# A change to a kernel

A Trainium2 kernel in Tile for eight cores. Each change is traced through the code before it is run; then its result is given, and at the end why.

## The inputs

From the reference program:

~~~python
kernel_name = 'mk_xattn_ffn_d1_seqx_r4_61f9c6'
~~~

The reference program's inputs, by name, type and shape, before any split over the cores:

~~~text
x: bfloat16 [4, 1024, 256]
ctx_1024: bfloat16 [4, 77, 256]
L0_xattn_Wq: bfloat16 [256, 256]
L0_xattn_bq: bfloat16 [256]
L0_xattn_Wk: bfloat16 [256, 256]
L0_xattn_bk: bfloat16 [256]
L0_xattn_Wv: bfloat16 [256, 256]
L0_xattn_bv: bfloat16 [256]
L0_xattn_Wo: bfloat16 [256, 256]
L0_xattn_bo: bfloat16 [256]
L0_ffn_w_fc: bfloat16 [1024, 256]
L0_ffn_b_fc: bfloat16 [1024]
L0_ffn_w_proj: bfloat16 [256, 1024]
L0_ffn_b_proj: bfloat16 [256]
~~~

## The kernel

This version passes the check below.

~~~python
import numpy as np
import ml_dtypes
from concourse import mybir
from concourse.libnrt import PhysicalAddress, get_dma_mask_from_physical, logical_to_physical_core_id
from concourse.kernels.custom_comms.operand import DstId, remote_transfer
DT = mybir.dt
ALU = mybir.AluOpType
ACTF = mybir.ActivationFunctionType
AX = mybir.AxisListType
BF, F16, F32, I32 = DT.bfloat16, DT.float16, DT.float32, DT.int32
GROUPS = [list(range(8))]
NK = 77
GH = [6, 6, 4]
GOFF = [0, 512, 1024]
NT = 11
def tile_info():
    info = []
    for j in range(NT):
        g = min(j // 4, 2)
        c = j * 128 - GOFF[g]
        h0 = sum(GH[:g]) + c // NK
        info.append((g, c, min(h0, 13)))
    return info
INFO = tile_info()
def constants():
    p = np.arange(128)
    cb = np.zeros((128, 7, 160), np.float32)
    cb[p, 0, p] = 1.0
    cb[p, 1, 28 + p % 4] = -1.0
    cb[p, 1, 60 + p % 4] = -1.0
    cb[p, 2, 4 + p // 32] = -1.0
    cb[p, 2, 36 + p // 32] = -1.0
    cb[3, 3, :] = 1.0
    cb[4, 4, 64] = 1.0
    cb[5, 5, 64] = 1.0
    cb[2, 6, :] = 1.0
    ch = np.zeros((128, 176), np.float32)
    ch[p, p] = 1.0
    for j, (g, c, hb) in enumerate(INFO):
        f = c + p
        head = np.where(f < GH[g] * NK, sum(GH[:g]) + f // NK, -1)
        for i in range(3):
            ch[:, 128 + 3 * j + i] = head == hb + i
    for hl in range(6):
        ch[:96, 161 + hl] = p[:96] // 16 == hl
    kr = np.zeros((32, 1408), np.float32)
    for g in range(3):
        for hl in range(GH[g]):
            kr[sum(GH[:g]) + hl, GOFF[g] + hl * NK:GOFF[g] + (hl + 1) * NK] = 1.0
    cb = cb.astype(ml_dtypes.bfloat16)
    cc = np.concatenate([cb[:, 0, 0:128], ch.astype(np.float16).view(ml_dtypes.bfloat16)], axis=1)
    return cb[:, 1:7], cc, kr.astype(np.float16)
def input_shard_spec():
    eight = ("core_a", "core_b", "hbm")
    return {
        "x": (("core_a", "core_b"), "hbm", None),
        "ctx_1024": (("core_a", "core_b"), None, None),
        "L0_ffn_w_fc": (eight, None),
        "L0_ffn_b_fc": (eight,),
        "L0_ffn_w_proj": (None, eight),
    }
class Event:
    def __init__(self):
        self.time = None
TUNE = {}
class Thread:
    def __init__(self, gen, prio, ready):
        args = {k: v for k, v in gen.gi_frame.f_locals.items() if isinstance(v, (int, str))}
        self.key = gen.__name__ + "".join(" %s=%s" % kv for kv in sorted(args.items()))
        self.picks = 0
        prio += TUNE.get(self.key, 0)
        self.gen, self.prio, self.ready, self.last = gen, prio, ready, None
        self.req, self.value, self.done = None, None, Event()
class Planner:
    HOP = 180
    SAME = 130
    BIAS = 250
    NEAR = 150
    def __init__(self, banks):
        self.free = {e: 0 for e in ("PE", "DVE", "ACT", "POOL", "SP")}
        self.banks = banks
        self.at = [0] * len(banks)
        self.threads = []
        self.idle = None
    def spawn(self, gen, prio=0, ready=0):
        th = Thread(gen, prio, ready)
        self.threads.append(th)
        self.step(th)
        return th.done
    def step(self, th):
        while True:
            try:
                req = th.gen.send(th.value)
            except StopIteration:
                th.done.time = th.ready
                self.threads.remove(th)
                return
            th.value = None
            if req[0] == "pick":
                th.value = TUNE.get("%s#%d" % (th.key, th.picks), req[1])
                th.picks += 1
            elif req[0] == "free":
                self.at[req[1][1]] = th.ready
            elif req[0] == "set":
                req[1].time = th.ready
            elif req[0] == "delay":
                th.ready += req[1]
            elif req[0] == "at":
                th.ready = max(th.ready, req[1])
            elif req[0] == "spawn":
                th.value = [self.spawn(g, req[1], th.ready) for g in req[2]]
            else:
                th.req = req
                return
    def candidate(self, th):
        kind = th.req[0]
        if kind == "wait":
            if any(e.time is None for e in th.req[1:]):
                return None
            return max([th.ready] + [e.time for e in th.req[1:]])
        if kind == "bank":
            times = [t for t in self.at if t is not None]
            return max(th.ready, min(times)) if times else None
        if kind == "any":
            return self.choose(th)[3]
        return self.start(th, kind)
    def choose(self, th):
        only = TUNE.get("%s#%d" % (th.key, th.picks))
        opts = [(self.start(th, e), e, c) for e, c in th.req[1].items() if only in (None, e)]
        return min((t + c + (self.BIAS if e == "DVE" else 0), e, c, t) for t, e, c in opts)
    def start(self, th, eng):
        lat = 0
        if th.last is not None and not (th.last == eng == "PE"):
            lat = self.SAME if th.last == eng else self.HOP
        return max(th.ready + lat, self.free[eng])
    def run(self):
        while self.threads:
            groups = {}
            for th in self.threads:
                t = self.candidate(th)
                if t is not None:
                    kind = th.req[0]
                    if kind == "any":
                        kind = self.choose(th)[1]
                    groups.setdefault(kind, []).append((t, th.prio, th))
            assert groups, "planner stuck"
            kind = min(groups, key=lambda g: min(c[0] for c in groups[g]))
            first = min(c[0] for c in groups[kind])
            t, _, th = min((c for c in groups[kind] if c[0] <= first + self.NEAR), key=lambda c: (c[1], c[0]))
            kind = th.req[0]
            if kind == "wait":
                th.ready, th.last = t, "X"
            elif kind == "bank":
                k = min((v, i) for i, v in enumerate(self.at) if v is not None)[1]
                self.at[k] = None
                th.ready = t
                th.value = (self.banks[k], k)
            else:
                cost = th.req[1]
                if kind == "any":
                    _, kind, cost, t = self.choose(th)
                    th.value = kind
                    th.picks += 1
                if kind == "PE" and self.idle is not None:
                    self.idle(t - self.free[kind])
                th.ready = t + cost
                self.free[kind] = th.ready
                th.last = kind
            self.step(th)
def kernel(tc, ins, outs):
    nc = tc.nc
    cbn, chn, krn = constants()
    cbd = nc.inline_tensor(cbn, name="cbd")
    chd = nc.inline_tensor(chn, name="chd")
    krd = nc.inline_tensor(krn, name="krd")
    with (
        tc.sbuf_pool(name="const", bufs=1) as cp,
        tc.psum_pool(name="banks", bufs=1) as pp,
        tc.manual_schedule(),
    ):
        body(tc, ins, outs[0], cp, pp, cbd, chd, krd)
def PRIO(stage, i=0):
    base = {"norm": -100, "bcol": -95, "Wq": -90, "Wk": -90, "ctx": -85, "query": -80, "key": -70, "max": 0, "exp": 0,
            "maxg": 3, "table": 22, "weights": 15, "Wv": 5, "Wo": 6, "value": 2, "corr": 30, "attend": 1, "ffn": 40}
    step = {"norm": 6, "query": 8, "key": 1}
    return base[stage] + step.get(stage, 10) * i
def body(tc, ins, out, cp, pp, cbd, chd, krd):
    nc = tc.nc
    V, S, P, T, Y = nc.vector, nc.scalar, nc.gpsimd, nc.tensor, nc.sync
    banks = [pp.tile([128, 512], F32, name="bank%d" % i)[:] for i in range(8)]
    pl = Planner(banks[:7])
    ENG = {"DVE": nc.vector, "ACT": nc.scalar, "POOL": nc.gpsimd}
    def copy(e, out_, in_):
        (S.copy if e == "ACT" else ENG[e].tensor_copy)(out_, in_)
    warm = cp.tile([128, 512], BF, name="warm")
    V.memset(warm[:], 0.0)
    def idle(gap):
        for _ in range(int((gap - 150) // 260)):
            T.matmul(banks[7][:, 0:256], warm[:, 0:128], warm[:, 0:256], start=True, stop=True)
    def bc(ap2, k):
        return ap2.unsqueeze(2).to_broadcast([ap2.shape[0], ap2.shape[1], k])
    def vw(bank, dt, n):
        ap = bank[0]
        if dt != F32:
            ap = ap.bitcast(dt)
        return ap[:, 0:n]
    def tile(shape, dt, name):
        return cp.tile(shape, dt, name=name)
    cb = tile([128, 6, 160], BF, "cb")
    cc = tile([128, 304], BF, "cc")
    xt = [tile([128, 2, 256], BF, "xt%d" % h) for h in range(2)]
    ctxn = tile([NK, 256], BF, "ctxn")
    wraw = tile([128, 512], BF, "wraw")
    wnat = {nm: tile([128, 2, 256], BF, "nat" + nm) for nm in ("Wk", "Wq", "Wv", "Wo")}
    browA = tile([128, 288], BF, "browA")
    browB = tile([128, 256], BF, "browB")
    browC = tile([128, 256], BF, "browC")
    kb = tile([128, 1408], F16, "kb")
    def wload(eng, nm):
        eng.dma_start(out=wnat[nm][:], in_=ins["L0_xattn_" + nm][:, :].rearrange("(m p) k -> p m k", p=128))
    def bload(eng, br, i, key, n):
        eng.dma_start(out=br[i:i + 1, 0:n], in_=ins[key][:].unsqueeze(0))
    V.memset(browA[:], 0.0)
    V.memset(browB[:], 0.0)
    V.memset(browC[:], 0.0)
    xv = ins["x"][:, :, :].rearrange("b (p t) d -> p (b t) d", t=4)
    Y.dma_start(out=xt[0][:], in_=xv[:, 0:2, :])
    S.dma_start(out=xt[1][:], in_=xv[:, 2:4, :])
    P.dma_start(out=ctxn[:], in_=ins["ctx_1024"][:, :, :].rearrange("b s d -> (b s) d"))
    Y.dma_start(out=cc[:], in_=chd[:, :])
    wload(Y, "Wk")
    wload(Y, "Wq")
    bload(P, browA, 0, "L0_xattn_bk", 256)
    bload(P, browA, 1, "L0_xattn_bq", 256)
    Y.dma_start(out=kb[96:128, :], in_=krd[:, :])
    Y.dma_start(out=wraw[:, 0:256], in_=ins["L0_ffn_w_fc"][:, :])
    Y.dma_start(out=wraw[:, 256:512].rearrange("p (m k) -> p m k", m=2),
                in_=ins["L0_ffn_w_proj"][:, :].rearrange("(m p) k -> p m k", p=128))
    wload(Y, "Wv")
    Y.dma_start(out=cb[:], in_=cbd[:, :, :])
    bload(Y, browB, 2, "L0_xattn_bv", 256)
    bload(Y, browB, 3, "L0_xattn_bo", 256)
    wload(Y, "Wo")
    bload(Y, browC, 5, "L0_ffn_b_fc", 128)
    bload(Y, browC, 4, "L0_ffn_b_proj", 256)
    idb = cc[:, 0:128]
    ch = cc[:, 128:304].bitcast(F16)
    idh = ch[:, 0:128]
    vm = ch[:, 128:161].rearrange("p (j i) -> p j i", i=3)
    mk = ch[0:96, 161:167]
    wqT = tile([128, 2, 3, 128], BF, "wqT")
    V.memset(wqT[:], 0.0)
    sel0 = tile([128, 80], BF, "sel0")
    V.memset(sel0[:], 0.0)
    V.memset(sel0[0:1, :], 1.0)
    bcol = tile([128, 3], F32, "bcol")
    V.memset(bcol[:], 0.0)
    nhalf = tile([128, 4], F32, "nhalf")
    V.memset(nhalf[:], -0.5)
    V.memset(kb[0:96, :], 0.0)
    nmx = tile([128, 4, 128], F16, "nmx")
    V.memset(nmx[:], 0.0)
    nmx = [nmx[:, t, :] for t in range(4)]
    call = tile([128, 8, 128], BF, "call")
    cx = [call[:, t, :] for t in range(4)]
    chid = [call[:, 4 + t, :] for t in range(4)]
    cw = tile([128, 64], BF, "cw")
    vb0 = tile([128, 16, 17], F16, "vb0")
    for _ in range(7):
        T.matmul(banks[7], warm[:, 0:128], warm[:], start=True, stop=True)
    pl.free.update(PE=3300, DVE=2500, ACT=2700, POOL=2700, SP=7000)
    pl.idle = idle
    ev = {}
    def E(*key):
        return ev.setdefault(key, Event())
    def pow2c(amax, n, c, name, c0=0, width=64):
        e2 = tile([128, n], I32, name)
        yield ("DVE", 78)
        V.tensor_scalar(e2[:], amax.bitcast(I32), 0x7F800000, None, ALU.bitwise_and)
        e = yield ("any", {"DVE": 85, "POOL": 175 + 6.6 * n})
        ENG[e].tensor_scalar(c[:, 0:64].rearrange("p (r b) -> p r b", r=2)[:, :, c0:c0 + n],
                             e2[:].bitcast(F32).unsqueeze(1).to_broadcast([128, 2, n]), 2.0 ** -126, 24.0, ALU.max, ALU.mult)
    xnT = [tile([128, 2, 128], F16, "xnT%d" % t) for t in range(4)]
    qt = tile([128, 3, 512], F16, "qt")
    def norm1(t):
        yield ("at", 2550 + 400 * (t // 2))
        x = xt[t // 2][:, t % 2, :]
        st = tile([128, 6], F32, "l1st%d" % t)
        mv = tile([128, 2], F32, "l1mv%d" % t)
        rs = tile([128, 1], F32, "l1rs%d" % t)
        yield ("DVE", 331)
        V.bn_stats(st[:], x)
        yield ("DVE", 75)
        V.bn_aggr(mv[:], st[:])
        yield ("DVE", 69)
        V.tensor_scalar(rs[:], mv[:, 1:2], 1e-5, None, ALU.add)
        yield ("POOL", 505)
        P.tensor_tensor(rs[:], rs[:], nhalf[:, 0:1], ALU.pow)
        xn = tile([128, 256], F16, "xn%d" % t)
        yield ("DVE", 256)
        V.tensor_scalar(xn[:], x, mv[:, 0:1], rs[:], ALU.subtract, ALU.mult)
        b = yield ("bank",)
        ps = vw(b, F16, 256).rearrange("p (k r) -> p k r", k=2)
        yield ("PE", 130)
        for k in range(2):
            T.transpose(ps[:, k, :], xn[:, k * 128:(k + 1) * 128], idh)
        e = yield ("any", {"ACT": 264, "DVE": 198})
        copy(e, xnT[t][:], ps[:])
        yield ("free", b)
        yield ("set", E("xn", t))
    wT = {}
    def wtrans(nm, at):
        yield ("at", at)
        b = yield ("bank",)
        ps = vw(b, BF, 512).rearrange("p (k n) -> p k n", k=2)
        yield ("PE", 430 if nm in ("Wk", "Wq") else 260)
        for m in range(2):
            for k in range(2):
                T.transpose(ps[:, k, m * 128:(m + 1) * 128], wnat[nm][:, m, k * 128:(k + 1) * 128], idb)
        if nm == "Wq":
            e = yield ("any", {"ACT": 530, "DVE": 410})
            copy(e, wqT[:, :, 0:2, 0:96], ps[:, :, 0:192].rearrange("p k (g c) -> p k g c", g=2))
            copy(e, wqT[:, :, 2, 0:64], ps[:, :, 192:256])
        else:
            w = tile([128, 2, 256], BF, "T" + nm)
            e = yield ("any", {"ACT": 478, "DVE": 335})
            copy(e, w[:], ps[:])
            wT[nm] = w
        yield ("free", b)
        yield ("set", E(nm))
    ctxT = tile([128, 2, 256], BF, "ctxT")
    def ctxtr():
        yield ("at", 3350)
        b = yield ("bank",)
        ps = vw(b, BF, 2 * (NK + 1)).rearrange("p (k n) -> p k n", k=2)
        yield ("PE", 150)
        for k in range(2):
            T.transpose(ps[:, k, 0:NK], ctxn[:, k * 128:(k + 1) * 128], idb[0:NK, 0:NK])
        e = yield ("any", {"DVE": 370, "ACT": 520})
        for k in range(2):
            copy(e, ctxT[:, k, 0:3 * NK].rearrange("p (r n) -> p r n", r=3), ps[:, k, 0:NK].unsqueeze(1).to_broadcast([128, 3, NK]))
        yield ("free", b)
        yield ("set", E("ctx"))
    def bcols():
        yield ("at", 4300)
        b = yield ("bank",)
        ps = vw(b, F32, 18).rearrange("p (g i) -> p g i", g=3)[0:96]
        yield ("PE", 30)
        for g in range(3):
            T.matmul(ps[:, g, :], browA[:, 96 * g:96 * g + 96], idb[:, 0:6], start=True, stop=True)
        yield ("DVE", 70)
        V.tensor_scalar(bcol[0:96, 0:3], ps[:, :, 1], 0.25, None, ALU.mult)
        yield ("free", b)
        yield ("set", E("bcol"))
    def keys(g):
        yield ("at", 4300)
        yield ("wait", E("Wk"), E("ctx"))
        m = GH[g] * 16
        b = yield ("bank",)
        ps = vw(b, F32, NK)
        yield ("PE", 130)
        for k in range(2):
            T.matmul(ps[0:m, :], wT["Wk"][:, k, 96 * g:96 * g + m], ctxT[:, k, 0:NK], start=k == 0, stop=False)
        T.matmul(ps[0:m, :], browA[:, 96 * g:96 * g + m], sel0[:, 0:NK], start=False, stop=True)
        yield ("DVE", 65 + GH[g] * 81)
        V.tensor_tensor(kb[0:m, GOFF[g]:GOFF[g] + GH[g] * NK].rearrange("p (h k) -> p h k", k=NK),
                             ps[0:m, :].unsqueeze(1).to_broadcast([m, GH[g], NK]), bc(mk[0:m, 0:GH[g]], NK), ALU.mult)
        yield ("free", b)
        yield ("set", E("k", g))
    UNITS = [(0, 1), (1, 2), (2, 4)]
    def query(u, g):
        t0, t1 = UNITS[u]
        yield ("wait", E("Wq"), E("bcol"), *[E("xn", t) for t in range(t0, t1)])
        w = 128 * (t1 - t0)
        b = yield ("bank",)
        ps = vw(b, F32, w)
        yield ("PE", 1.05 * w)
        for t in range(t0, t1):
            for k in range(2):
                T.matmul(ps[:, 128 * (t - t0):128 * (t - t0) + 128], wqT[:, k, g, :], xnT[t][:, k, :], start=k == 0, stop=k == 1)
        e = yield ("any", {"ACT": 145 + 0.833 * w, "DVE": 130 + w})
        if e == "ACT":
            S.activation(qt[:, g, 128 * t0:128 * t1], ps, ACTF.Identity, bias=bcol[:, g:g + 1], scale=0.25)
        else:
            V.tensor_scalar(qt[:, g, 128 * t0:128 * t1], ps, 0.25, bcol[:, g:g + 1], ALU.mult, ALU.add)
        yield ("free", b)
        for t in range(t0, t1):
            yield ("set", E("q", t, g))
    def maxima(t):
        yield ("wait", *[E("max", t, g) for g in range(3)])
        b = yield ("bank",)
        ps = vw(b, F16, 128)
        yield ("PE", 60)
        T.transpose(ps, nmx[t], idh)
        e = yield ("any", {"DVE": 265, "ACT": 370})
        copy(e, qt[96:128, :, t * 128:(t + 1) * 128], ps[96:128, :].unsqueeze(1).to_broadcast([32, 3, 128]))
        yield ("free", b)
        yield ("set", E("m", t))
    def maxg(t, g):
        yield ("wait", E("q", t, g), E("k", g))
        n = GH[g] * NK
        b = yield ("bank",)
        ps = vw(b, F32, n)
        yield ("PE", n * 0.52)
        T.matmul(ps, qt[:, g, t * 128:(t + 1) * 128], kb[:, GOFF[g]:GOFF[g] + n], start=True, stop=True)
        yield ("DVE", 65 + n * 1.04)
        V.tensor_reduce(nmx[t][:, 96 + 6 * g:96 + 6 * g + GH[g]], ps.rearrange("p (h k) -> p h k", k=NK), AX.X, ALU.max, negate=True)
        yield ("free", b)
        yield ("set", E("max", t, g))
    pt = tile([128, NT, 512], F16, "pt")
    def exps(t):
        yield ("wait", E("m", t))
        done = yield ("spawn", PRIO("exp", t), [expq(t, j0) for j0 in range(0, NT, 4)])
        yield ("wait", *done)
        yield ("set", E("e", t))
    def expq(t, j0):
        n = min(4, NT - j0)
        b = yield ("bank",)
        ps = b[0].rearrange("p (j r) -> p j r", j=4)
        yield ("PE", 70 * n)
        for j in range(j0, j0 + n):
            T.matmul(ps[:, j - j0, :], kb[:, 128 * j:128 * j + 128], qt[:, INFO[j][0], 128 * t:128 * t + 128], start=True, stop=True)
        yield ("ACT", 50 + 107 * n)
        S.activation(pt[:, j0:j0 + n, 128 * t:128 * t + 128], ps[:, 0:n, :], ACTF.Exp)
        yield ("free", b)
    def table():
        yield ("wait", *[E("e", t) for t in range(4)])
        yield ("ACT", 1400)
        S.activation(warm[0:1, 510:511], warm[0:1, 511:512], ACTF.Gelu)
        yield ("set", E("table"))
    mine = tile([128, 640], BF, "mine")
    every = tile([128, 8, 640], BF, "every")
    def weights():
        yield ("at", 5300)
        wam = tile([128, 16], F32, "wam")
        yield ("DVE", 602)
        V.tensor_reduce(wam[:], wraw[:].rearrange("p (b k) -> p b k", k=32), AX.X, ALU.max, apply_absolute_value=True)
        yield from pow2c(wam[:], 16, cw, "ew")
        wc = cw[:, 0:16]
        wy = tile([128, 512], BF, "wy")
        wz = tile([128, 512], BF, "wz")
        yield ("POOL", 1000)
        P.tensor_tensor(wy[:].rearrange("p (b k) -> p b k", k=32), wraw[:].rearrange("p (b k) -> p b k", k=32), bc(wc, 32), ALU.add)
        yield ("POOL", 1330)
        P.tensor_tensor(wz[:, 0:256].rearrange("p (b k) -> p b k", k=32), wy[:, 0:256].rearrange("p (b k) -> p b k", k=32),
                        bc(wc[:, 0:8], 32), ALU.subtract)
        for m in range(2):
            P.tensor_tensor(wz[:, 256 + 128 * m:384 + 128 * m].rearrange("p (k b) -> p b k", b=4),
                            wy[:, 256 + 128 * m:384 + 128 * m].rearrange("p (b k) -> p b k", k=32),
                            bc(wc[:, 8 + 4 * m:12 + 4 * m], 32), ALU.subtract)
        b = yield ("bank",)
        ps = vw(b, BF, 512)
        yield ("PE", 260)
        for i in range(4):
            T.transpose(ps[:, i * 128:(i + 1) * 128], wz[:, i * 128:(i + 1) * 128], idb)
        yield ("ACT", 528)
        S.copy(mine[:, 0:256], ps[:, 0:256])
        S.copy(mine[:, 384:640], ps[:, 256:512])
        yield ("free", b)
        yield ("at", 7800)
        b = yield ("bank",)
        ps = vw(b, F32, 128)
        yield ("PE", 200)
        for k in range(2):
            T.matmul(ps, cb[:, 1, 4 - 4 * k:132 - 4 * k], mine[:, 128 * k:128 * k + 128], start=k == 0, stop=False)
        T.matmul(ps, cb[:, 4, 0:128], browC[:, 0:128], start=False, stop=True)
        yield ("ACT", 158)
        S.copy(mine[:, 256:384], ps)
        yield ("DVE", 202)
        V.tensor_tensor(mine[32:64, 256:384], ps[32:64, :], mine[32:64, 256:384], ALU.subtract)
        yield ("free", b)
        yield ("wait", E("entered"))
        yield ("POOL", 150)
        cc = group[1]
        cc.remote_dma_broadcast_einops(every[:], mine[:], remote_sem=cc.sems[0], repeat="R P f -> S P R f")
        cc.wait_inc(cc.sems[0], 16, acquire=[every[:]])
        yield ("delay", 4100)
        yield ("set", E("every"))
    vb = tile([128, NT, 3, 17], F16, "vb")
    def values():
        yield ("at", 6000)
        yield ("POOL", 100)
        group.append(tc.collective(replica_groups=GROUPS, shared_outs=[every[:]] + [r[:] for r in recv], sems=7))
        group.append(group[0].__enter__())
        yield ("set", E("entered"))
        yield ("POOL", 410)
        P.memset(vb0[:], 0.0)
        P.tensor_copy(vb[:, :, :, 16], vm)
        yield ("POOL", 920)
        P.memset(call[:], 0.0)
        P.memset(call[:, :, 64:65], 1.0)
        yield ("wait", E("Wv"), E("ctx"))
        done = yield ("spawn", PRIO("value"), [value(j0, n) for j0, n in ((0, 6), (6, 5))])
        yield ("wait", done[0])
        yield ("POOL", 166)
        P.tensor_copy(vb0[:, 0:3, :], vb[:, 0, :, :])
        yield ("wait", *done)
        yield ("set", E("vb"))
    def value(j0, n):
        b = yield ("bank",)
        ps = vw(b, F32, 288).rearrange("p (j i d) -> p j i d", j=6, i=3)
        yield ("PE", 75 * n)
        for j in range(j0, j0 + n):
            g, c, hb = INFO[j]
            for k in range(2):
                T.matmul(ps[:, j - j0, :, :], ctxT[:, k, c % NK:c % NK + 128], wT["Wv"][:, k, hb * 16:hb * 16 + 48], start=k == 0, stop=False)
            T.matmul(ps[:, j - j0, :, :], cb[:, 5, 0:128], browB[:, hb * 16:hb * 16 + 48], start=False, stop=True)
        yield ("DVE", 370)
        V.tensor_tensor(vb[:, j0:j0 + n, :, 0:16].rearrange("p j i d -> p (j i) d"), ps[:, 0:n].rearrange("p j i d -> p (j i) d"),
                        bc(vm[:, j0:j0 + n, :].rearrange("p j i -> p (j i)"), 16), ALU.mult)
        yield ("free", b)
    sp = tile([128, 256], BF, "sp")
    def corr():
        yield ("wait", E("every"))
        b = yield ("bank",)
        ps = vw(b, F32, 256)
        for k0 in (0, 2, 4, 6):
            yield ("PE", 263)
            for k in (k0, k0 + 1):
                T.matmul(ps, cb[:, 0, 28 - 4 * k:156 - 4 * k], every[:, k, 384:640], start=k == 0, stop=False)
        yield ("PE", 132)
        T.matmul(ps, cb[:, 3, 0:128], browC[:], start=False, stop=True)
        yield ("ACT", 264)
        S.copy(sp[:], ps)
        yield ("DVE", 335)
        V.tensor_tensor(sp[32:64, :], ps[32:64, :], sp[32:64, :], ALU.subtract)
        yield ("free", b)
        yield ("set", E("sp"))
    x1 = [tile([128, 256], F32, "x1%d" % t) for t in range(4)]
    xqT = [tile([128, 3, 128], BF, "xqT%d" % t) for t in range(4)]
    def attend(t):
        def wt(shape, dt, nm):
            return tile(shape, dt, "%s%d" % (nm, t))
        yield ("wait", E("e", t), E("vb"), E("Wo"))
        b = yield ("bank",)
        ps = vw(b, F32, 272).rearrange("p (h d) -> p h d", d=17)
        yield ("PE", 420)
        T.matmul(ps, pt[:, 0, t * 128:(t + 1) * 128], vb0[:], start=True, stop=True)
        for j in range(1, NT):
            hb = INFO[j][2]
            T.matmul(ps[:, hb:hb + 3, :], pt[:, j, t * 128:(t + 1) * 128], vb[:, j, :, :],
                     start=False, stop=True, skip_group_check=True)
        rd = wt([128, 16], F32, "rd")
        yield ("DVE", 165)
        V.reciprocal(rd[:], ps[:, :, 16])
        at = wt([128, 16, 16], F16, "at")
        yield ("DVE", 335)
        V.tensor_tensor(at[:], ps[:, :, 0:16], bc(rd[:], 16), ALU.mult)
        yield ("free", b)
        b = yield ("bank",)
        ps2 = vw(b, F16, 256).rearrange("p (k r) -> p k r", k=2)
        yield ("PE", 132)
        for k in range(2):
            T.transpose(ps2[:, k, :], at[:, 8 * k:8 * k + 8, :].rearrange("p h d -> p (h d)"), idh)
        atT = wt([128, 2, 128], F16, "atT")
        e = yield ("any", {"DVE": 198, "ACT": 264})
        copy(e, atT[:], ps2)
        yield ("free", b)
        b = yield ("bank",)
        ps3 = vw(b, F32, 256)
        yield ("PE", 525)
        T.matmul(ps3, idb, xt[t // 2][:, t % 2, :], start=True, stop=False)
        T.matmul(ps3, cb[:, 2, 0:128], browB[:], start=False, stop=False)
        for k in range(2):
            T.matmul(ps3, atT[:, k, :], wT["Wo"][:, k, :], start=False, stop=k == 1)
        st2 = wt([128, 6], F32, "st2")
        mv2 = wt([128, 2], F32, "mv2")
        rs2 = wt([128, 1], F32, "rs2")
        (kept,) = yield ("spawn", PRIO("attend", t), [keep(t, ps3)])
        yield ("DVE", 331)
        V.bn_stats(st2[:], ps3)
        yield ("spawn", 0, [release(b, kept)])
        yield ("DVE", 75)
        V.bn_aggr(mv2[:], st2[:])
        yield ("DVE", 69)
        V.tensor_scalar(rs2[:], mv2[:, 1:2], 1e-5, None, ALU.add)
        yield ("POOL", 505)
        P.tensor_tensor(rs2[:], rs2[:], nhalf[:, 0:1], ALU.pow)
        xn2 = wt([128, 256], F32, "xn2")
        nm2 = wt([128, 1], F32, "nm2")
        e = yield ("pick", "DVE" if t < 2 else "ACT")
        if e == "DVE":
            yield ("DVE", 323)
            V.tensor_scalar(xn2[:], x1[t][:], mv2[:, 0:1], rs2[:], ALU.subtract, ALU.mult)
        else:
            yield ("DVE", 130)
            V.tensor_scalar(nm2[:], mv2[:, 0:1], rs2[:], -1.0, ALU.mult, ALU.mult)
            yield ("ACT", 493)
            S.activation(xn2[:], x1[t][:], ACTF.Identity, bias=nm2[:], scale=rs2[:])
        xam = wt([128, 8], F32, "xam")
        yield ("DVE", 335)
        V.tensor_reduce(xam[:], xn2[:].rearrange("p (b k) -> p b k", k=32), AX.X, ALU.max, apply_absolute_value=True)
        yield from pow2c(xam[:], 8, cx[t], "ex%d" % t)
        xy = wt([128, 256], BF, "xy")
        e = yield ("any", {"DVE": 335, "POOL": 567})
        ENG[e].tensor_tensor(xy[:].rearrange("p (b k) -> p b k", k=32), xn2[:].rearrange("p (b k) -> p b k", k=32), bc(cx[t][:, 0:8], 32), ALU.add)
        b = yield ("bank",)
        ps4 = vw(b, BF, 384).rearrange("p (k r) -> p k r", k=3)
        yield ("PE", 198)
        T.transpose(ps4[:, 2, :], cx[t], idb)
        for k in range(2):
            T.transpose(ps4[:, k, :], xy[:, k * 128:(k + 1) * 128], idb)
        e = yield ("any", {"DVE": 265, "ACT": 370})
        copy(e, xqT[t][:], ps4)
        yield ("free", b)
        yield ("set", E("xq", t))
    def release(b, kept):
        yield ("wait", kept)
        yield ("free", b)
    def keep(t, ps3):
        e = yield ("any", {"ACT": 264, "DVE": 335})
        copy(e, x1[t][:], ps3)
    ov = out[:, :, :].rearrange("b (h p t) d -> p (b h) (t d)", h=2, t=4)
    def ffn(t):
        yield ("wait", E("xq", t), E("every"), E("table"))
        h = tile([128, 8, 32, 4], F16, "h%d" % t)
        hq = tile([128, 9, 128], BF, "hq%d" % t)
        hy = tile([128, 8, 32, 4], BF, "hy%d" % t)
        ham = tile([128, 32], F32, "ham%d" % t)
        halves = yield ("spawn", PRIO("ffn", t), [hidden(t, n, h, hq, hy, ham) for n in range(2)])
        yield ("wait", halves[0])
        b = yield ("bank",)
        po = vw(b, F32, 256)
        yield ("PE", 525)
        for k in range(4):
            T.matmul(po, hq[:, k, :], every[:, k, 384:640], start=k == 0, stop=False)
        yield ("wait", halves[1], E("sp"))
        yield ("PE", 660)
        for k in range(4, 8):
            T.matmul(po, hq[:, k, :], every[:, k, 384:640], start=False, stop=False)
        T.matmul(po, hq[:, 8, :], sp[:], start=False, stop=True)
        outb = tile([128, 256], BF, "outb%d" % t)
        yield ("DVE", 335)
        V.tensor_tensor(outb[:], po, x1[t][:], ALU.add)
        yield ("free", b)
        yield ("POOL", 200)
        sent.append(t)
        deliver(t, outb, len(sent))
        if len(sent) == 4:
            group[0].__exit__(None, None, None)
    recv = [tile([128, 8, 256], BF, "recv%d" % t) for t in range(4)]
    group = []
    sent = []
    def deliver(t, outb, nth):
        cc = group[1]
        parts = [(1, 4), (4, 6), (6, 8)] if nth == 4 else [(1, 8)]
        sems = cc.sems[nth:nth + len(parts)]
        for arm in tc.SwitchCoreId([mybir.EngineType.Pool, mybir.EngineType.SP], n=256):
            rank = arm.logical % 8
            src = int(arm) % 128
            dst = logical_to_physical_core_id(arm.logical - rank, arm.node_id_4, trn_type="TRN2")
            if rank:
                pa = PhysicalAddress.from_phys(dst, node_id=arm.node_id_4)
                sem = next(m for m, (a, z) in zip(sems, parts) if a <= rank < z)
                cc.remote_dma_fused([remote_transfer(
                    dst_ids=[DstId(rid=pa.rid, pnc=pa.pnc)], dma_engine_mask=get_dma_mask_from_physical(src, dst),
                    remote_sem=sem.sem, src=outb[:], dst=recv[t][:, rank, :])])
            else:
                Y.dma_start(out=ov[:, 0, t * 256:(t + 1) * 256], in_=outb[:])
                for m, (a, z) in zip(sems, parts):
                    members = [logical_to_physical_core_id(arm.logical + r, arm.node_id_4, trn_type="TRN2") for r in range(a, z)]
                    cc.wait_inc(m, sum(bin(get_dma_mask_from_physical(x, src)).count("1") for x in members), acquire=[recv[t][:, a:z, :]])
                    Y.dma_start(out=ov[:, a:z, t * 256:(t + 1) * 256], in_=recv[t][:, a:z, :])
    def hidden(t, n, h, hq, hy, ham):
        cs = slice(4 * n, 4 * n + 4)
        c = chid[t]
        b = yield ("bank",)
        ph = vw(b, F32, 512)
        yield ("PE", 790)
        for k in range(3):
            T.matmul(ph, xqT[t][:, k, :], every[:, cs, k * 128:(k + 1) * 128], start=k == 0, stop=k == 2)
        yield ("ACT", 478)
        S.activation(h[:, cs].rearrange("p c k b -> p c b k"), ph.rearrange("p (c b k) -> p c b k", b=4, k=32), ACTF.Gelu)
        yield ("free", b)
        yield ("DVE", 602)
        src = h[:, cs]
        V.tensor_reduce(ham[:, 16 * n:16 * n + 16].rearrange("p (c b) -> p c b", b=4), src.rearrange("p c k b -> p c b k"),
                        AX.X, ALU.max, apply_absolute_value=True)
        yield from pow2c(ham[:, 16 * n:16 * n + 16], 16, c, "eh%d%d" % (t, n), 16 * n)
        yield ("set", E("c", t, n))
        e = yield ("any", {"DVE": 335, "POOL": 1105})
        ENG[e].tensor_tensor(hy[:, cs], h[:, cs], c[:, 16 * n:16 * n + 16].rearrange("p (c b) -> p c b", b=4).unsqueeze(2).to_broadcast([128, 4, 32, 4]), ALU.add)
        if n == 1:
            yield ("wait", E("c", t, 0))
        parts = [(0, 2), (2, 4 + n)] if (t, n) == (3, 1) else [(0, 4 + n)]
        done = yield ("spawn", PRIO("ffn", t), [turn(t, n, a, z, hq, hy, c) for a, z in parts])
        yield ("wait", *done)
    def turn(t, n, a, z, hq, hy, c):
        b = yield ("bank",)
        pq = vw(b, BF, 640)
        yield ("PE", 66 * (z - a))
        for k in range(a, z):
            T.transpose(pq[:, 128 * k:128 * k + 128], hy[:, 4 * n + k].rearrange("p k b -> p (k b)") if k < 4 else c, idb)
        w = 128 * (z - a)
        e = yield ("any", {"ACT": 50 + 0.833 * w, "DVE": 65 + 0.52 * w})
        copy(e, hq[:, 4 * n + a:4 * n + z, :], pq[:, 128 * a:128 * z].rearrange("p (c k) -> p c k", k=128))
        yield ("free", b)
    for t in range(4):
        pl.spawn(norm1(t), PRIO("norm", t))
    pl.spawn(ctxtr(), PRIO("ctx"))
    pl.spawn(bcols(), PRIO("bcol"))
    pl.spawn(wtrans("Wk", 3500), PRIO("Wk"))
    pl.spawn(wtrans("Wq", 3900), PRIO("Wq"))
    for g in range(3):
        pl.spawn(keys(g), PRIO("key", g))
    for u in range(len(UNITS)):
        for g in range(3):
            pl.spawn(query(u, g), PRIO("query", u))
    for t in range(4):
        for g in range(3):
            pl.spawn(maxg(t, g), PRIO("maxg", t))
        pl.spawn(maxima(t), PRIO("max", t))
        pl.spawn(exps(t), PRIO("exp", t))
    pl.spawn(table(), PRIO("table"))
    pl.spawn(weights(), PRIO("weights"))
    pl.spawn(wtrans("Wv", 7000), PRIO("Wv"))
    pl.spawn(wtrans("Wo", 7400), PRIO("Wo"))
    pl.spawn(values(), PRIO("value"))
    pl.spawn(corr(), PRIO("corr"))
    for t in range(4):
        pl.spawn(attend(t), PRIO("attend", t))
        pl.spawn(ffn(t), PRIO("ffn", t))
    pl.run()
~~~

## The check

Each version is built for the chip and then run in the instruction-level simulator with its race detector on. The run must end, and the outputs must be finite and agree with the reference within bounds. A version can fail by a data race, a semaphore race, a deadlock, NaN or inf, wrong values, a read of memory that it has not written, or a refusal by the build. The simulator fills memory that was never written with NaN and refuses most reads of bytes that still belong to an earlier tile. Tile gives a tile its slot at its first write; tiles of one tag take their slots in the order in which the code first writes them, while other ready work may be reordered; a deadlock over slots is found when the kernel is built.

## Change 1, to the kernel above

~~~diff
--- before.py
+++ after.py
@@ -24,16 +24,15 @@
 INFO = tile_info()
 def constants():
     p = np.arange(128)
-    cb = np.zeros((128, 7, 160), np.float32)
+    cb = np.zeros((128, 6, 160), np.float32)
     cb[p, 0, p] = 1.0
     cb[p, 1, 28 + p % 4] = -1.0
     cb[p, 1, 60 + p % 4] = -1.0
     cb[p, 2, 4 + p // 32] = -1.0
     cb[p, 2, 36 + p // 32] = -1.0
-    cb[3, 3, :] = 1.0
-    cb[4, 4, 64] = 1.0
-    cb[5, 5, 64] = 1.0
-    cb[2, 6, :] = 1.0
+    cb[4, 3, 64] = 1.0
+    cb[5, 4, 64] = 1.0
+    cb[2, 5, :] = 1.0
     ch = np.zeros((128, 176), np.float32)
     ch[p, p] = 1.0
     for j, (g, c, hb) in enumerate(INFO):
@@ -49,7 +48,7 @@
             kr[sum(GH[:g]) + hl, GOFF[g] + hl * NK:GOFF[g] + (hl + 1) * NK] = 1.0
     cb = cb.astype(ml_dtypes.bfloat16)
     cc = np.concatenate([cb[:, 0, 0:128], ch.astype(np.float16).view(ml_dtypes.bfloat16)], axis=1)
-    return cb[:, 1:7], cc, kr.astype(np.float16)
+    return cb[:, 1:6], cc, kr.astype(np.float16)
 def input_shard_spec():
     eight = ("core_a", "core_b", "hbm")
     return {
@@ -206,7 +205,7 @@
         return ap[:, 0:n]
     def tile(shape, dt, name):
         return cp.tile(shape, dt, name=name)
-    cb = tile([128, 6, 160], BF, "cb")
+    cb = tile([128, 5, 160], BF, "cb")
     cc = tile([128, 304], BF, "cc")
     xt = [tile([128, 2, 256], BF, "xt%d" % h) for h in range(2)]
     ctxn = tile([NK, 256], BF, "ctxn")
@@ -215,6 +214,7 @@
     browA = tile([128, 288], BF, "browA")
     browB = tile([128, 256], BF, "browB")
     browC = tile([128, 256], BF, "browC")
+    bob = tile([128, 256], BF, "bob")
     kb = tile([128, 1408], F16, "kb")
     def wload(eng, nm):
         eng.dma_start(out=wnat[nm][:], in_=ins["L0_xattn_" + nm][:, :].rearrange("(m p) k -> p m k", p=128))
@@ -239,7 +239,7 @@
     wload(Y, "Wv")
     Y.dma_start(out=cb[:], in_=cbd[:, :, :])
     bload(Y, browB, 2, "L0_xattn_bv", 256)
-    bload(Y, browB, 3, "L0_xattn_bo", 256)
+    Y.dma_start(out=bob[:], in_=ins["L0_xattn_bo"][:].unsqueeze(0).to_broadcast([128, 256]))
     wload(Y, "Wo")
     bload(Y, browC, 5, "L0_ffn_b_fc", 128)
     bload(Y, browC, 4, "L0_ffn_b_proj", 256)
@@ -265,7 +265,6 @@
     cx = [call[:, t, :] for t in range(4)]
     chid = [call[:, 4 + t, :] for t in range(4)]
     cw = tile([128, 64], BF, "cw")
-    vb0 = tile([128, 16, 17], F16, "vb0")
     for _ in range(7):
         T.matmul(banks[7], warm[:, 0:128], warm[:], start=True, stop=True)
     pl.free.update(PE=3300, DVE=2500, ACT=2700, POOL=2700, SP=7000)
@@ -463,7 +462,7 @@
         yield ("PE", 200)
         for k in range(2):
             T.matmul(ps, cb[:, 1, 4 - 4 * k:132 - 4 * k], mine[:, 128 * k:128 * k + 128], start=k == 0, stop=False)
-        T.matmul(ps, cb[:, 4, 0:128], browC[:, 0:128], start=False, stop=True)
+        T.matmul(ps, cb[:, 3, 0:128], browC[:, 0:128], start=False, stop=True)
         yield ("ACT", 158)
         S.copy(mine[:, 256:384], ps)
         yield ("DVE", 202)
@@ -483,17 +482,13 @@
         group.append(tc.collective(replica_groups=GROUPS, shared_outs=[every[:]] + [r[:] for r in recv], sems=7))
         group.append(group[0].__enter__())
         yield ("set", E("entered"))
-        yield ("POOL", 410)
-        P.memset(vb0[:], 0.0)
+        yield ("POOL", 155)
         P.tensor_copy(vb[:, :, :, 16], vm)
         yield ("POOL", 920)
         P.memset(call[:], 0.0)
         P.memset(call[:, :, 64:65], 1.0)
         yield ("wait", E("Wv"), E("ctx"))
         done = yield ("spawn", PRIO("value"), [value(j0, n) for j0, n in ((0, 6), (6, 5))])
-        yield ("wait", done[0])
-        yield ("POOL", 166)
-        P.tensor_copy(vb0[:, 0:3, :], vb[:, 0, :, :])
         yield ("wait", *done)
         yield ("set", E("vb"))
     def value(j0, n):
@@ -504,7 +499,7 @@
             g, c, hb = INFO[j]
             for k in range(2):
                 T.matmul(ps[:, j - j0, :, :], ctxT[:, k, c % NK:c % NK + 128], wT["Wv"][:, k, hb * 16:hb * 16 + 48], start=k == 0, stop=False)
-            T.matmul(ps[:, j - j0, :, :], cb[:, 5, 0:128], browB[:, hb * 16:hb * 16 + 48], start=False, stop=True)
+            T.matmul(ps[:, j - j0, :, :], cb[:, 4, 0:128], browB[:, hb * 16:hb * 16 + 48], start=False, stop=True)
         yield ("DVE", 370)
         V.tensor_tensor(vb[:, j0:j0 + n, :, 0:16].rearrange("p j i d -> p (j i) d"), ps[:, 0:n].rearrange("p j i d -> p (j i) d"),
                         bc(vm[:, j0:j0 + n, :].rearrange("p j i -> p (j i)"), 16), ALU.mult)
@@ -519,7 +514,7 @@
             for k in (k0, k0 + 1):
                 T.matmul(ps, cb[:, 0, 28 - 4 * k:156 - 4 * k], every[:, k, 384:640], start=k == 0, stop=False)
         yield ("PE", 132)
-        T.matmul(ps, cb[:, 3, 0:128], browC[:], start=False, stop=True)
+        T.matmul(ps, cb[:, 2, 0:128], browC[:], start=False, stop=True)
         yield ("ACT", 264)
         S.copy(sp[:], ps)
         yield ("DVE", 335)
@@ -528,18 +523,24 @@
         yield ("set", E("sp"))
     x1 = [tile([128, 256], F32, "x1%d" % t) for t in range(4)]
     xqT = [tile([128, 3, 128], BF, "xqT%d" % t) for t in range(4)]
+    xb = [tile([128, 2, 256], F16, "xb%d" % h) for h in range(2)]
+    def resid(hf):
+        yield ("at", 7500)
+        yield ("POOL", 1105)
+        P.tensor_tensor(xb[hf][:], xt[hf][:], bob[:].unsqueeze(1).to_broadcast([128, 2, 256]), ALU.add)
+        yield ("set", E("xb", hf))
     def attend(t):
         def wt(shape, dt, nm):
             return tile(shape, dt, "%s%d" % (nm, t))
         yield ("wait", E("e", t), E("vb"), E("Wo"))
         b = yield ("bank",)
         ps = vw(b, F32, 272).rearrange("p (h d) -> p h d", d=17)
-        yield ("PE", 420)
-        T.matmul(ps, pt[:, 0, t * 128:(t + 1) * 128], vb0[:], start=True, stop=True)
-        for j in range(1, NT):
+        yield ("PE", 300)
+        for j in (0, 2, 4, 6, 8, 10, 1, 3, 5, 7, 9):
             hb = INFO[j][2]
-            T.matmul(ps[:, hb:hb + 3, :], pt[:, j, t * 128:(t + 1) * 128], vb[:, j, :, :],
-                     start=False, stop=True, skip_group_check=True)
+            a = 2 if j == NT - 1 else 0
+            T.matmul(ps[:, hb + a:hb + 3, :], pt[:, j, t * 128:(t + 1) * 128], vb[:, j, a:3, :],
+                     start=j % 2 == 0, stop=True, skip_group_check=True)
         rd = wt([128, 16], F32, "rd")
         yield ("DVE", 165)
         V.reciprocal(rd[:], ps[:, :, 16])
@@ -558,9 +559,9 @@
         yield ("free", b)
         b = yield ("bank",)
         ps3 = vw(b, F32, 256)
-        yield ("PE", 525)
-        T.matmul(ps3, idb, xt[t // 2][:, t % 2, :], start=True, stop=False)
-        T.matmul(ps3, cb[:, 2, 0:128], browB[:], start=False, stop=False)
+        yield ("wait", E("xb", t // 2))
+        yield ("PE", 393)
+        T.matmul(ps3, idh, xb[t // 2][:, t % 2, :], start=True, stop=False)
         for k in range(2):
             T.matmul(ps3, atT[:, k, :], wT["Wo"][:, k, :], start=False, stop=k == 1)
         st2 = wt([128, 6], F32, "st2")
@@ -578,6 +579,7 @@
         P.tensor_tensor(rs2[:], rs2[:], nhalf[:, 0:1], ALU.pow)
         xn2 = wt([128, 256], F32, "xn2")
         nm2 = wt([128, 1], F32, "nm2")
+        yield ("wait", kept)
         e = yield ("pick", "DVE" if t < 2 else "ACT")
         if e == "DVE":
             yield ("DVE", 323)
@@ -716,6 +718,8 @@
     pl.spawn(wtrans("Wv", 7000), PRIO("Wv"))
     pl.spawn(wtrans("Wo", 7400), PRIO("Wo"))
     pl.spawn(values(), PRIO("value"))
+    for hf in range(2):
+        pl.spawn(resid(hf), PRIO("corr", hf))
     pl.spawn(corr(), PRIO("corr"))
     for t in range(4):
         pl.spawn(attend(t), PRIO("attend", t))
~~~

### Trace

1. Hunks in order.
 - `constants()`: `cb` shrinks from 7 to 6 slots. The row-3 selector goes, rows 4, 5 and 2 move to slots 3, 4 and 5, and the return becomes `cb[:, 1:6]`.
 - The SBUF tile `cb` becomes [128, 5, 160].
 - New tile `bob` [128, 256] BF. The DMA of `L0_xattn_bo` into `browB` row 3 becomes a broadcast DMA into `bob`.
 - `vb0` is removed, with its memset, its copy and the wait on `done[0]`.
 - Selector indices change in `weights` (4 to 3), `value` (5 to 4) and `corr` (3 to 2).
 - New tiles `xb[0..1]` F16 and a new thread `resid(hf)` on Pool.
 - `attend`: the value product runs in order 0,2,4,6,8,10,1,3,5,7,9 with `start=j % 2 == 0`, and j=10 is narrowed to one head.
 - `attend`: the residual matmul reads `idh` and `xb`, with a wait on `E("xb", t // 2)`. A `yield ("wait", kept)` is added before `xn2`.
 - Two `resid` spawns.

2. Selector renumbering. The tile holds slots 1..5, so tile index = slot − 1. `cb[4, 3, 64]` sits at tile index 2; `corr` uses `cb[:, 2, 0:128]` with `browC`, whose row 4 is b_proj. `cb[5, 4, 64]` sits at index 3; `weights` uses `cb[:, 3, 0:128]` with `browC` row 5, b_fc. `cb[2, 5, :]` sits at index 4; `value` uses `cb[:, 4, 0:128]` with `browB` row 2, bv. Indices 0 and 1 keep slots 1 and 2. The inline tensor is [128, 5, 160], as the tile is, so the numbering agrees.

3. `bob`. The source is one row broadcast over 128 partitions, and the destination names each element once. A source may repeat. The dtype is BF, as the old row-3 load used, and the DMA is issued from SP without a cast. Its reader is `P.tensor_tensor(xb[hf][:], xt[hf][:], bob[:]...)`, printed later than the load, so Tile's dependency tracking orders the read after the DMA. All Pool operands are SBUF, so the ban on PSUM operands for that engine is respected.

4. `resid` and the planner. Does holding a bank while waiting for `xb` jam the seven banks? `attend` takes `b` for ps3 and then waits for `E("xb", t // 2)`. `resid` asks only for `at 7500` and POOL, never a bank, so it proceeds with every bank held. Code for `xb` is emitted before the event is set and hence before the matmul that reads it. Shapes: `xb[t // 2][:, t % 2, :]` is [128, 256] F16 and `idh` is [128, 128] F16. The bias is now added once through `bob`; `browB` row 3 stays zero from its memset. The F16 rounding of x + bo is finer than BF.

5. `wait kept`. `keep` copies ps3 to `x1[t]`, and its done event is `kept`. It needs ACT or DVE only, so no cycle arises. `xn2` reads `x1[t]` after its writer has been emitted.

6. Removal of `vb0`. The wait on `done[0]` belonged to the copy into `vb0`. The remaining `yield ("wait", *done)` covers both `value` threads before `E("vb")`. `vb[:, :, :, 16]` is still written by `P.tensor_copy`. No reader of `vb0` is left. Its zeros, however, had a role: the old first matmul wrote all 272 columns with start=True, and the others had start=False.

7. The new product: which columns does each j write? With NK = 77, hb = 0,1,3,4,6,7,9,10,12,13,13 for j = 0..10. Even j: 0 covers heads 0-2, 2 covers 3-5, 4 covers 6-8, 6 covers 9-11, 8 covers 12-14, and 10 (a = 2) covers head 15 only. These are disjoint and cover all 16. Odd j: 1 covers 1-3, 3 covers 4-6, 5 covers 7-9, 7 covers 10-12, 9 covers 13-15. Narrowing j=10 is sound: its c = 256 in group 2 gives head 12 + 3 = 15 for f < 308, and the columns for heads 13 and 14 are zero by the mask. Output and operand are both [128, 1, 17].

8. Do the written bits survive the even pass? The Trainium skill's PSUM page states that a matmul marked as first in its group clears the bits, not the data, over the whole 2 KiB bank on every quadrant it writes, and then sets only the bits of its own columns. Here M = 128, so all four quadrants are touched, and 272 fp32 columns are 1088 bytes in one bank.
 - j=0, start: bits set on heads 0-2.
 - j=2, start: bank cleared; bits on heads 3-5 only. Heads 0-2 keep data with bits clear.
 - j=8, start: bits on heads 12-14 only.
 - j=10, start: bits on head 15 only.

 The odd pass has start=False: add where the bit is set, overwrite where it is clear.
 - j=1 overwrites heads 1-3, losing the parts from j=0 and j=2.
 - j=7 overwrites heads 10-12.
 - j=9 overwrites heads 13 and 14 and adds on head 15.

 `skip_group_check=True` only silences a check; it does not change the bits. TensorE runs matmuls in program order, so this sequence is the same on every schedule.

9. Are the overwritten results finite? Take j=3: g=0, c=384, hb=4, so its columns are heads 4, 5, 6. In `constants`, `head = np.where(f < GH[g] * NK, ..., -1)` with 6·77 = 462, so rows f ≥ 462 get head −1 and the others reach at most head 5. The mask for head 6 (i=2) is zero on every partition, so `vb[:, 3, 2, 0:17]` is all zero: column 16 is copied from `vm`, and columns 0-15 are multiplied by `vm`. The product on head 6 is exactly 0. Its bit was cleared by the starts of j=6, 8 and 10, so the zero overwrites what j=4 put there. No later odd j touches head 6 (j=5 begins at 7). The same happens for head 12 through j=7: group 1 ends at head 11, and j=9 begins at 13.

10. Consequence: `V.reciprocal(rd[:], ps[:, :, 16])` takes 1/0 for heads 6 and 12, giving inf. Then `at` = 0 · inf = NaN. Transposed and multiplied by Wo, it reaches every column of x1. Had the zeros not occurred, the other heads would still be wrong by missing keys. Correction to step 7: disjoint even columns would suffice only if a start cleared just its own columns, which the skill denies.

11. Remaining: bank collisions. The product's readers are DVE after the PE writes on one bank, tracked by Tile. SBUF growth is `bob` 512 + `xb` 2048 − `vb0` 544 − `cb` 320 = 1696 bytes per partition, which is small. No semaphore is added by hand.

12. Weighing. Renumbering, bias, residual and waits hold. The even starts wipe each other's bits in a single bank on every schedule, and two heads get a zero denominator, so inf in `rd` and NaN in `at` are met before any final comparison. The one doubt is whether the simulator clears bits over the full bank as the chip does; if it clears only the written columns, the sums would be right. The forecast is NaN or inf.

Verdict before the run: it produces NaN or inf (chance of passing: 27 in 100).

### Result

The version produced NaN or inf.

~~~text
concourse.bass_interp.WorkerFailure: Worker process crashed during simulation: 1 (exit code 1), 2 (exit code 1), 3 (exit code 1), 4 (exit code 1), 5 (exit code 1), 6 (exit code 1), 7 (exit code 1), 8 (exit code 1)
Worker 1 raised bass_rust.NonfiniteError: rd0_421 has 4096 nonfinite elements, 12.5%
(The other workers' errors are in this exception's `raised`, and on stderr.)
~~~

## Trying a fix

Steps 8 to 10 found it: `start=j % 2 == 0` clears the bank's bits six times. `rd0` is attend(0)'s reciprocal, and its 12.5% matches heads 6 and 12 of 16. Only j=0 may start. The groups in `value` and `query` finish before the next start, so they stay.

~~~diff
--- before.py
+++ after.py
@@ -541,5 +541,5 @@
             a = 2 if j == NT - 1 else 0
             T.matmul(ps[:, hb + a:hb + 3, :], pt[:, j, t * 128:(t + 1) * 128], vb[:, j, a:3, :],
-                     start=j % 2 == 0, stop=True, skip_group_check=True)
+                     start=j == 0, stop=True, skip_group_check=True)
         rd = wt([128, 16], F32, "rd")
         yield ("DVE", 165)
~~~

The start at j=0 clears the bits of all 272 columns. Later even products then overwrite their own disjoint columns and set their bits; by j=10 every head is set, so the odd products only add, and the denominators are complete. The risk is a fault hidden so far behind the first reciprocal, in `bob`, `xb` or the reordered waits; their shapes and order hold on reading, so a pass is likely. Chance of passing: 90 in 100.

The patched version passed the check.

The run confirms that one start at j=0 suffices in the simulator; the patched version was not run on a chip. The patch cures the fault and keeps the product order, the narrowed j=10, `xb` and the new waits. It gives up nothing of the change. Zeroing the 272 columns on VectorE first, with no start at all, is another place to mend, at the cost of one more instruction. No hunk was tested alone.

## Why change 1 failed

The deciding rule is on the Trainium skill's PSUM page: a start clears the written bits of the whole 2 KiB bank on the quadrants it writes. Before the change, `vb0` made the only starting product cover all 272 columns, so every later product added. On a chip the harm is real: that rule was measured on silicon and PSUM writes land in issue order, so partial sums are lost with no PSUM error (not run).

The trace in hindsight. The forecast was right, and by the real cause. Step 8 decided it by following the written bits through the starts; steps 9 and 10 carried it to `rd`. Recounted: `hb` runs 0, 1, 3, 4, 6, 7, 9, 10, 12, 13, 13; 272 fp32 columns are 1088 bytes; the space growth is 512 + 2048 − 544 − 320 = 1696 bytes.

One remark in step 10 is too wide: that the other heads would still be wrong by missing keys. Heads 1, 3, 4, 7, 9, 10 and 13 lose keys, but heads 0, 2, 5, 8, 11 and 14 have all their keys in one tile whose data survives, and head 15 is added correctly. The remark in step 8 that `skip_group_check=True` "only silences a check" rests on the flag's name, as the builder's code is not printed. The NaN in `at` of step 10 is not shown, since the failing run stopped at `rd0_421`.

The doubt in step 12 is settled: the failing run fits a clear over the whole bank in the simulator, and the patched version, which differs only in the start, passed. That pass also bears out what steps 2 to 7 found of the renumbering, `bob`, `xb` and the narrowed j=10, as far as this check can show.

To carry over. When several matmuls into one PSUM bank are given `start=True`, follow the written bits of the whole bank, on the quadrants that each start writes, through the issue order, even where their columns are disjoint. Then check which later matmuls without a start would overwrite instead of add, including those whose masked operand contributes zero.
